# A change to a kernel

A Trainium2 kernel in raw Bass. Each change is traced through the code before it is run; then its result is given, and at the end why.

## The inputs

From the reference program:

~~~python
kernel_name = 'mk_seq_postln_d1_jaxref_r8_7d66d2'
~~~

The reference program's inputs, by name, type and shape:

~~~text
L0_attn_x: float32 [4, 1024, 256]
L0_attn_in_proj_w: float32 [1160, 256]
L0_attn_conv_w: float32 [640, 4]
L0_attn_conv_b: float32 [640]
L0_attn_dt_bias: float32 [8]
L0_attn_A_log: float32 [8]
L0_attn_D: float32 [8]
L0_attn_ssm_norm_w: float32 [512]
L0_attn_out_proj_w: float32 [256, 512]
L0_attn_norm_mamba_w: float32 [256]
L0_attn_norm_moe_w: float32 [256]
L0_attn_gate_w: float32 [8, 256]
L0_attn_w1: float32 [8, 1024, 256]
L0_attn_w2: float32 [8, 256, 1024]
L0_attn_sp1_w: float32 [128, 256]
L0_attn_sp1_b: float32 [128]
L0_attn_sp2_w: float32 [128, 128]
L0_attn_sp2_b: float32 [128]
L0_attn_harm_w: float32 [5, 128]
L0_attn_harm_b: float32 [5]
L0_attn_unc_w: float32 [1, 128]
L0_attn_unc_b: float32 [1]
L0_attn_tox_w: float32 [1, 128]
L0_attn_tox_b: float32 [1]
L0_ffn_w_gate: int8 [256, 1024]
L0_ffn_w_up: int8 [256, 1024]
L0_ffn_w_down: int8 [1024, 256]
L0_ffn_s_gate: float32 [1024]
L0_ffn_s_up: float32 [1024]
L0_ffn_s_down: float32 [256]
~~~

## The kernel

This version passes the check below. Parts that the changes do not touch are left out, as marked.

~~~python
from contextlib import ExitStack
import concourse.bass as bass
from concourse import mybir
F32 = mybir.dt.float32
F32R = mybir.dt.float32r
I32 = mybir.dt.int32
U32 = mybir.dt.uint32
I8 = mybir.dt.int8
ALU = mybir.AluOpType
ACT = mybir.ActivationFunctionType
AX = mybir.AxisListType
P = 128
D = 256
KD = D // P
B, L = 4, 1024
T = B * L
DI = 512
KI = DI // P
NS = 64
NH = 8
HD = DI // NH
CONV = DI + 2 * NS
KC = CONV // P
TAPS = 4
PROJ = 2 * DI + 2 * NS + NH
COL_X, COL_BC, COL_DT = DI, 2 * DI, 2 * DI + 2 * NS
GT = 512
CH = GT // P
NG = T // GT
NE = 8
FF = 1024
KF = FF // P
ROWS = 256
RT = ROWS // P
REGION = T + ROWS
RMS_EPS = 1e-6
LN_EPS = 1e-5
A_LOG_MAX = 80.0
DECAY_MIN = -1e30
SMALL = 1.0 / 64
SOFT_LINKS = 11
ROUTE_LINKS = 14
SMALL_DMAS = 8 + 2 * CH
TILES = KC + KI
ITEMS, FIRST, PAD_ROW, TABLE = 0, NE + 1, 2 * NE + 2, 3 * NE + 2
def bcast(ap, dim, n):
    ap = ap.unsqueeze(dim)
    shape = list(ap.shape)
    shape[dim] = n
    return ap.to_broadcast(shape)
def flat(ap):
    return ap.rearrange("p a b -> p (a b)")
def wait(eng, sem, value):
    if not (isinstance(value, int) and value == 0):
        eng.wait_ge(sem, value)
FFN_W = 2 * KD * FF + KF * D
MAX_ITEMS = 2 * T // ROWS + NE
LA_T = 4
FUSED, POOL_PARTS, PAIRS = 4, 5, (NG - 4) // 2
MIX_NORM, Y_NORM, MIX_LATE = 4, 7, 3
class Pass:
    def __init__(self, eng, sem):
        self.eng, self.sem, self.times, self.total = eng, sem, 1, 0
    def __call__(self):
        self.eng.sem_inc(self.sem, 1)
        self.total += self.times
    def done(self):
        self.eng.wait_ge(self.sem, self.total)
class Link:
    def __init__(self, eng, sem, base):
        self.eng, self.sem, self.base, self.n = eng, sem, base, 0
    def __call__(self, instruction, passed=None):
        self.n += 1
        instruction.then_inc(self.sem, 1)
        self.eng.wait_ge(self.sem, self.base + self.n)
        if passed:
            passed()
def mamba_phase(nc, io, dram, cst, routing):
    with ExitStack() as ctx:
        def sb(name, shape, dt=F32):
            return ctx.enter_context(nc.sbuf_tensor(name, shape, dt))
        def sem(name):
            return ctx.enter_context(nc.semaphore(name))
        ident, le, gt, lt, ones = cst["ident"], cst["le"], cst["gt"], cst["lt"], cst["ones"]
# ... lines 85 to 129 left out
        x_res = sb("x_res", [P, 2, CH, D])
# ... lines 131 to 141 left out
        row_u = sb("row_u", [P, 2, CH * 2], U32)
# ... lines 143 to 145 left out
        rows_all, gap_all = routing["rows"], routing["gap"]
        bank = [ctx.enter_context(nc.psum_tensor(f"bank{i}", [P, 512], F32)) for i in range(8)]
# ... lines 148 to 191 left out
            def store(g, j):
                wait(sp, s["xres_stored"], 16 * g)
                sp.wait_ge(s["xres_ready"], CH * (g + 1))
                sp.dma_start(dram["x_res"][g], x_res[:, j]).then_inc(s["xres_stored"], 16)
# ... lines 196 to 258 left out
            def zeroed(g):
                return g // 2 + 1 if isinstance(g, int) else zero_index[0]
# ... lines 261 to 420 left out
            def transposes(g, j):
                for k in range(KD):
                    wait(pe, s["tile_out"], TILES * g)
                    for c in range(CH):
                        if k == 0:
                            pe.wait_ge(s["xn_ready"], CH * g + c + 1)
                        i = nc.tensor.transpose(proj_ps[k][:, c * P:(c + 1) * P],
                                                x_norm[:, c, k * P:(k + 1) * P], ident[:])
                    i.then_inc(s["ht_ps"], 1)
# ... lines 430 to 855 left out
def expert_phase(nc, io, dram, cst, routing):
    with ExitStack() as ctx:
        def sb(name, shape, dt=F32):
            return ctx.enter_context(nc.sbuf_tensor("e_" + name, shape, dt))
        def sem(name):
            return ctx.enter_context(nc.semaphore("e_" + name))
        ident, moe_w, table = cst["ident"], cst["moe_w"], routing["table"]
# ... lines 863 to 868 left out
        x_hi = sb("x_hi", [P, KD, ROWS], F32R)
        x_lo = sb("x_lo", [P, KD, ROWS], F32R)
# ... lines 871 to 875 left out
        shift = sb("shift", [P, 2 * CH * NG])
        share, gap_all = routing["share"], routing["gap"]
        pairs = KF // 2
        bank = [ctx.enter_context(nc.psum_tensor(f"e_bank{i}", [P, 512], F32)) for i in range(7)]
        h_ps, xt_ps, y_ps = bank[0:pairs], bank[pairs], bank[pairs + 1:]
# ... lines 881 to 951 left out
            def x_parts(i):
                act.wait_ge(s["xt_done"], i + 2)
                for k in range(KD):
                    nc.scalar.activation(x_hi[:, k], xt_ps[:, k * ROWS:(k + 1) * ROWS], ACT.Copy,
                                         scale=moe_w[:, k:k + 1]).then_inc(s["x_hi_ready"], 1)
# ... lines 957 to 998 left out
            def transposes(i):
                pe.wait_ge(s["x_in"], 16 * (i + 1))
                for k in range(KD):
                    for r in range(RT):
                        t = nc.tensor.transpose(xt_ps[:, k * ROWS + r * P:k * ROWS + (r + 1) * P],
                                                x_rows[:, r, k * P:(k + 1) * P], ident[:])
                t.then_inc(s["xt_done"], 1)
# ... lines 1006 to 1042 left out
        def _(dve):
# ... lines 1044 to 1059 left out
            def x_parts(i):
                dve.wait_ge(s["x_hi_ready"], KD * (i + 1))
                for k in range(KD):
                    stt(x_lo[:, k], xt_ps[:, k * ROWS:(k + 1) * ROWS], moe_w[:, k:k + 1], x_hi[:, k].bitcast(F32),
                        ALU.mult, ALU.subtract).then_inc(s["x_lo_ready"], 1)
# ... lines 1065 to 1078 left out
            experts(dve, body)
def zeros_dram_view(dram):
    return dram["sent"][0:ROWS, :].rearrange("(r p) d -> p r d", p=P)
def ffn_phase(nc, io, dram, cst, routing, out):
    with ExitStack() as ctx:
        def sb(name, shape, dt=F32):
            return ctx.enter_context(nc.sbuf_tensor("f_" + name, shape, dt))
        def sem(name):
            return ctx.enter_context(nc.semaphore("f_" + name))
        ident, half, w = cst["ident"], cst["half"], cst["ffn_w"]
        wg = w[:, 0:KD * FF].rearrange("p (k f) -> p k f", k=KD)
        wu = w[:, KD * FF:2 * KD * FF].rearrange("p (k f) -> p k f", k=KD)
        wd = w[:, 2 * KD * FF:].rearrange("p (k d) -> p k d", k=KF)
        s_gu = sb("s_gu", [P, 2, KF])
        s_down = sb("s_down", [P, D])
        row_u = sb("f_row_u", [P, 2, 2 * CH], U32)
        back = sb("back", [P, 2, CH, 2, D])
        res = sb("res", [P, 2, CH, D])
        mixed = sb("mixed", [P, CH, D])
        bn = sb("bn", [P, 2, CH, 6])
        mv = sb("mv", [P, CH, 2])
        norm = sb("norm", [P, 3, CH])
        x1 = sb("x1", [P, 2, CH, D])
        x_hi = sb("f_x_hi", [P, KD, GT], F32R)
        x_lo = sb("f_x_lo", [P, KD, GT], F32R)
        gate = sb("gate", [P, 2, GT])
        fused = sb("fused", [P, FUSED, GT])
        f_hi = sb("f_hi", [P, KF, GT], F32R)
        f_lo = sb("f_lo", [P, KF, GT], F32R)
        y = sb("y", [P, CH, D])
        mv2 = sb("mv2", [P, CH, 2])
        norm2 = sb("norm2", [P, 3, CH])
        out_t = sb("out_t", [P, CH, D])
        rows_all, share = routing["back_rows"], routing["share"]
        bank = [ctx.enter_context(nc.psum_tensor(f"f_bank{i}", [P, 512], F32)) for i in range(8)]
        gate_ps, up_ps, xt_ps, down_ps = bank[0:2], bank[2:4], bank[4:6], bank[6:8]
        s = {n: sem(n) for n in (
            "scales_in", "rows_ready", "back_in0", "back_in1", "res_in0", "res_in1", "mixed_one", "mixed_both",
            "mix_stats", "mix_moments", "var_ready", "rs_ready", "shift_ready", "x1_ready",
            "xt_done", "x_hi_ready", "x_lo_ready", "gate_done", "up_done", "gate_ready", "fused_ready",
            "f_hi_ready", "pool_lo", "dve_lo", "down_done", "y_scaled", "y_ready", "y_stats", "y_moments",
            "var2_ready", "rs2_ready", "shift2_ready", "out_ready", "out_free", "out_stored", "pool_passed",
            "dve_passed")}
        block = ctx.enter_context(nc.Block())
        def groups(eng, group):
            group(0, 0, 0)
            with eng.Fori(0, PAIRS) as b:
                group(2 * b + 1, 1, b)
                group(2 * b + 2, 0, b + 1)
            for g in range(2 * PAIRS + 1, NG):
                group(g, g % 2, g // 2)
        def last(g, ahead):
            return isinstance(g, int) and g + ahead >= NG
        def first(g):
            return isinstance(g, int) and g == 0
        @block.sync
        def _(sp):
            sp.dma_start(s_gu[:], io["s_gu"]).then_inc(s["scales_in"], 16)
            sp.dma_start(s_down[:], io["s_down"].partition_broadcast(P)).then_inc(s["scales_in"], 16)
            sp.sem_inc(s["out_free"], 1)
            def fetch(g, j):
                if not (isinstance(g, int) and g < 2):
                    sp.wait_ge(s["var_ready"], g - 1)
                sp.dma_start(res[:, j], dram["x_res"][g]).then_inc(s[f"res_in{j}"], 16)
            def store(g):
                sp.wait_ge(s["out_ready"], g + 2)
                sp.dma_start(out[g], out_t[:]).then_inc(s["out_stored"], 16)
                sp.wait_ge(s["out_stored"], 16 * (g + 1))
                sp.sem_inc(s["out_free"], 1)
            def group(g, j, h):
                if not last(g, 2):
                    fetch(g + 2, j)
                if not first(g):
                    store(g - 1)
            fetch(0, 0)
            fetch(1, 1)
            groups(sp, group)
            store(NG - 1)
        @block.gpsimd
        def _(pool):
            passed = Pass(pool, s["pool_passed"])
            def gather(g, j, n):
                if n == 0:
                    pool.wait_ge(s["rows_ready"], g + 1)
                    if not (isinstance(g, int) and g < 2):
                        pool.wait_ge(s["var_ready"], g - 1)
                        passed()
                nc.gpsimd.indirect_dma_start(
                    out=back[:, j, n // 2, n % 2, :], out_offset=None, in_=dram["back"],
                    in_offset=bass.IndirectOffsetOnAxis(ap=row_u[:, j, n:n + 1], axis=0))\
                    .then_inc(s[f"back_in{j}"], 16)
            def deviation(g, tile, ready, done):
                pool.wait_ge(s[ready], g + 1)
                nc.gpsimd.tensor_tensor(tile[:, 1], tile[:, 0], half[:], ALU.pow).then_inc(s[done], 1)
            def part(g, f):
                pool.wait_ge(s["f_hi_ready"], KF * g + f + 1)
                nc.gpsimd.tensor_tensor(f_lo[:, f], fused[:, f % FUSED], f_hi[:, f].bitcast(F32), ALU.subtract)\
                    .then_inc(s["pool_lo"], 1)
            def group(g, j, h):
                for f in range(KF):
                    if f == MIX_NORM + (MIX_LATE if first(g) else 0) and not last(g, 1):
                        deviation(g + 1, norm, "var_ready", "rs_ready")
                    if f == Y_NORM and not first(g):
                        deviation(g - 1, norm2, "var2_ready", "rs2_ready")
                    if not last(g, 2):
                        gather(g + 2, j, f)
                    if 1 <= f <= POOL_PARTS:
                        part(g, f - 1)
            for n in range(2 * CH):
                gather(0, 0, n)
            deviation(0, norm, "var_ready", "rs_ready")
            for n in range(2 * CH):
                gather(1, 1, n)
            def counted(g, j, h):
                passed.times = 1 if isinstance(g, int) else PAIRS
                group(g, j, h)
            groups(pool, counted)
            passed.times = 1
            deviation(NG - 1, norm2, "var2_ready", "rs2_ready")
            passed.done()
        @block.scalar
        def _(act):
            act.wait_ge(s["scales_in"], 32)
            act.sem_inc(s["out_ready"], 1)
            def normalize(to, x, tile, done):
                for c in range(CH):
                    i = nc.scalar.activation(to[:, c], x[:, c], ACT.Identity, bias=tile[:, 2, c:c + 1],
                                             scale=tile[:, 1, c:c + 1])
                i.then_inc(s[done], 1)
            def scale1(g, j):
                act.wait_ge(s["shift_ready"], g + 1)
                if not (isinstance(g, int) and g < 2):
                    act.wait_ge(s["y_ready"], g - 1)
                normalize(x1[:, j], mixed, norm, "x1_ready")
            def scale2(g):
                act.wait_ge(s["shift2_ready"], g + 1)
                act.wait_ge(s["out_free"], g + 1)
                normalize(out_t, y, norm2, "out_ready")
            def x_parts(g):
                for k in range(KD):
                    act.wait_ge(s["xt_done"], KD * g + k + 1)
                    nc.scalar.activation(x_hi[:, k], xt_ps[k][:], ACT.Copy).then_inc(s["x_hi_ready"], 1)
            def part(g, f):
                act.wait_ge(s["fused_ready"], KF * g + f + 1)
                nc.scalar.activation(f_hi[:, f], fused[:, f % FUSED], ACT.Copy).then_inc(s["f_hi_ready"], 1)
            def group(g, j, h):
                for f in range(KF):
                    n = KF * g + f
                    act.wait_ge(s["gate_done"], n + 1)
                    wait(act, s["fused_ready"], n - 1 if f else KF * g)
                    nc.scalar.activation(gate[:, f % 2], gate_ps[f % 2][:], ACT.Silu, scale=s_gu[:, 0, f:f + 1])\
                        .then_inc(s["gate_ready"], 1)
                    if f:
                        part(g, f - 1)
                    if f == MIX_NORM + 1 + (1 if first(g) else 0) and not last(g, 1) and not first(g):
                        scale1(g + 1, 1 - j)
                part(g, KF - 1)
                if first(g):
                    scale1(1, 1)
                if not last(g, 1):
                    x_parts(g + 1)
                if not first(g):
                    scale2(g - 1)
            scale1(0, 0)
            x_parts(0)
            groups(act, group)
            scale2(NG - 1)
        @block.tensor
        def _(pe):
            mm = nc.tensor.matmul
            def transposes(g, j):
                pe.wait_ge(s["x1_ready"], g + 1)
                wait(pe, s["x_lo_ready"], KD * g)
                for k in range(KD):
                    for c in range(CH):
                        i = nc.tensor.transpose(xt_ps[k][:, c * P:(c + 1) * P], x1[:, j, c, k * P:(k + 1) * P],
                                                ident[:])
                    i.then_inc(s["xt_done"], 1)
            def units(g):
                pe.wait_ge(s["x_lo_ready"], KD * (g + 1))
                for f in range(KF):
                    n = KF * g + f
                    t = slice(f * P, (f + 1) * P)
                    for w_t, ps, done, freed in ((wg, gate_ps, "gate_done", "gate_ready"),
                                                 (wu, up_ps, "up_done", "fused_ready")):
                        wait(pe, s[freed], n - 1 if f else KF * g)
                        for k in range(KD):
                            mm(ps[f % 2][:], w_t[:, k, t], x_hi[:, k], start=k == 0, stop=False)
                            i = mm(ps[f % 2][:], w_t[:, k, t], x_lo[:, k], start=False, stop=k == KD - 1)
                        i.then_inc(s[done], 1)
            def down(g):
                wait(pe, s["y_scaled"], g)
                for c in range(CH):
                    o = down_ps[c // 2][:, (c % 2) * D:(c % 2 + 1) * D]
                    for k in range(KF):
                        if c == 0 and k < POOL_PARTS:
                            pe.wait_ge(s["pool_lo"], POOL_PARTS * g + k + 1)
                        elif c == 0:
                            pe.wait_ge(s["dve_lo"], (KF - POOL_PARTS) * g + k - POOL_PARTS + 1)
                        t = slice(c * P, (c + 1) * P)
                        mm(o, f_hi[:, k, t], wd[:, k], start=k == 0, stop=False)
                        i = mm(o, f_lo[:, k, t], wd[:, k], start=False, stop=k == KF - 1)
                    i.then_inc(s["down_done"], 1)
            def group(g, j, h):
                units(g)
                if not last(g, 1):
                    transposes(g + 1, 1 - j)
                down(g)
            transposes(0, 0)
            groups(pe, group)
        @block.vector
        def _(dve):
            passed = Pass(dve, s["dve_passed"])
            tt, stt, ts = nc.vector.tensor_tensor, nc.vector.scalar_tensor_tensor, nc.vector.tensor_scalar
            dve.wait_ge(s["scales_in"], 32)
            def rows(g, j):
                nc.vector.tensor_copy(row_u[:, j], rows_all[:, bass.ds(2 * CH * g, 2 * CH)])\
                    .then_inc(s["rows_ready"], 1)
            def mix_first(g, j, h):
                dve.wait_ge(s[f"back_in{j}"], 16 * 2 * CH * (h + 1))
                dve.wait_ge(s[f"res_in{j}"], 16 * (h + 1))
                wait(dve, s["x1_ready"], g)
                passed()
                for c in range(CH):
                    i = stt(mixed[:, c], back[:, j, c, 0], share[:, 0, bass.ds(CH * g + c, 1)], res[:, j, c],
                            ALU.mult, ALU.add)
                i.then_inc(s["mixed_one"], 1)
            def mix_second(g, j, h):
                dve.wait_ge(s["mixed_one"], g + 1)
                passed()
                for c in range(CH):
                    i = stt(mixed[:, c], back[:, j, c, 1], share[:, 1, bass.ds(CH * g + c, 1)], mixed[:, c],
                            ALU.mult, ALU.add)
                i.then_inc(s["mixed_both"], 1)
            def stats(g, n, x, ready, done):
                dve.wait_ge(s[ready], g + 1)
                passed()
                for c in range(CH):
                    i = nc.vector.bn_stats(bn[:, n, c], x[:, c])
                i.then_inc(s[done], 1)
            def moments(g, n, to, ready, done):
                dve.wait_ge(s[ready], g + 1)
                passed()
                for c in range(CH):
                    i = nc.vector.bn_aggr(to[:, c], bn[:, n, c])
                i.then_inc(s[done], 1)
            def variance(g, to, tile, ready, done):
                dve.wait_ge(s[ready], g + 1)
                ts(tile[:, 0], to[:, :, 1], LN_EPS, None, ALU.add).then_inc(s[done], 1)
            def shift(g, to, tile, ready, done):
                dve.wait_ge(s[ready], g + 1)
                stt(tile[:, 2], to[:, :, 0], -1.0, tile[:, 1], ALU.mult, ALU.mult).then_inc(s[done], 1)
            def scale_down(g, j):
                dve.wait_ge(s["down_done"], CH * (g + 1))
                dve.wait_ge(s["out_ready"], g + 1)
                for n in range(CH // 2):
                    i = tt(y[:, 2 * n:2 * n + 2], down_ps[n][:].rearrange("p (c d) -> p c d", c=2),
                           bcast(s_down[:], 1, 2), ALU.mult)
                i.then_inc(s["y_scaled"], 1)
            def add_x1(g, j):
                dve.wait_ge(s["y_scaled"], g + 1)
                tt(y[:], y[:], x1[:, j], ALU.add).then_inc(s["y_ready"], 1)
            def x_parts(g):
                for k in range(KD):
                    dve.wait_ge(s["x_hi_ready"], KD * g + k + 1)
                    tt(x_lo[:, k], xt_ps[k][:], x_hi[:, k].bitcast(F32), ALU.subtract)\
                        .then_inc(s["x_lo_ready"], 1)
            def fuse(g, f):
                n = KF * g + f
                dve.wait_ge(s["up_done"], n + 1)
                dve.wait_ge(s["gate_ready"], n + 1)
                if f >= FUSED:
                    dve.wait_ge(s["pool_lo"], POOL_PARTS * g + f - FUSED + 1)
                elif f == 0:
                    wait(dve, s["pool_lo"], POOL_PARTS * g)
                elif f == 1:
                    wait(dve, s["dve_lo"], (KF - POOL_PARTS) * g)
                stt(fused[:, f % FUSED], up_ps[f % 2][:], s_gu[:, 1, f:f + 1], gate[:, f % 2], ALU.mult, ALU.mult)\
                    .then_inc(s["fused_ready"], 1)
            def part(g, f):
                dve.wait_ge(s["f_hi_ready"], KF * g + f + 1)
                tt(f_lo[:, f], fused[:, f % FUSED], f_hi[:, f].bitcast(F32), ALU.subtract)\
                    .then_inc(s["dve_lo"], 1)
            def mix_step(n, g, j, h):
                if n == 0:
                    mix_first(g, j, h)
                if n == 1:
                    mix_second(g, j, h)
                if n == 2:
                    stats(g, 0, mixed, "mixed_both", "mix_stats")
                if n == 3:
                    moments(g, 0, mv, "mix_stats", "mix_moments")
                    variance(g, mv, norm, "mix_moments", "var_ready")
                if n == 4:
                    shift(g, mv, norm, "rs_ready", "shift_ready")
            def y_step(n, g, j):
                if n == 2:
                    scale_down(g, j)
                if n == 3:
                    add_x1(g, j)
                if n == 5:
                    stats(g, 1, y, "y_ready", "y_stats")
                if n == 6:
                    moments(g, 1, mv2, "y_stats", "y_moments")
                    variance(g, mv2, norm2, "y_moments", "var2_ready")
                if n == 7:
                    shift(g, mv2, norm2, "rs2_ready", "shift2_ready")
            def group(g, j, h):
                passed.times = 1 if isinstance(g, int) else PAIRS
                for f in range(KF):
                    fuse(g, f)
                    if f == 0 and not last(g, 2):
                        rows(g + 2, j)
                    if not first(g):
                        y_step(f, g - 1, 1 - j)
                    if not last(g, 1):
                        mix_step(f - (MIX_LATE if first(g) else 0), g + 1, 1 - j, h + j)
                    if f > POOL_PARTS:
                        part(g, f - 1)
                part(g, KF - 1)
                if not last(g, 1):
                    x_parts(g + 1)
            rows(0, 0)
            rows(1, 1)
            for n in range(5):
                mix_step(n, 0, 0, 0)
            x_parts(0)
            groups(dve, group)
            passed.times = 1
            for n in range(KF):
                y_step(n, NG - 1, (NG - 1) % 2)
            passed.done()
def build(nc, io, out):
    dram = {
        "sent": nc.dram_tensor("sent_rows", [NE * REGION, D], F32, kind="Internal").ap(),
        "back": nc.dram_tensor("back_rows", [MAX_ITEMS * ROWS, D], F32, kind="Internal").ap(),
        "x_res": nc.dram_tensor("x_res_dram", [NG, P, CH, D], F32, kind="Internal").ap(),
    }
    with ExitStack() as ctx:
        def sb(name, shape, dt=F32):
            return ctx.enter_context(nc.sbuf_tensor(name, shape, dt))
        cst = {n: sb(n, [P, P]) for n in ("ident", "le", "gt", "lt", "ones")}
        cst["half"] = sb("half", [P, CH])
        cst["zero1"] = sb("zero1", [P, 1])
        cst["moe_w"] = sb("moe_w", [P, KD])
        routing = {
            "rows": sb("rows_all", [P, 2 * CH * NG]),
            "back_rows": sb("back_rows_all", [P, 2 * CH * NG], U32),
            "step": sb("region_step", [P, NE]),
            "gap": sb("gap_all", [P, CH * NG]),
            "share": sb("share", [P, 2, CH * NG]),
            "table": sb("table", [1, TABLE], I32),
        }
        cst["started"] = ctx.enter_context(nc.semaphore("constants_ready"))
        with nc.semaphore("filled") as filled, nc.Block() as block:
            @block.gpsimd
            def _(pool):
                nc.gpsimd.memset(cst["zero1"][:], 0.0)
                nc.gpsimd.memset(cst["half"][:], -0.5)
                for n in ("ident", "le", "gt", "lt", "ones"):
                    i = nc.gpsimd.memset(cst[n][:], 0.0 if n == "ident" else 1.0)
                i.then_inc(filled, 1)
                pool.wait_ge(filled, 1)
                for n, op, mult, step in (("ident", ALU.not_equal, 1, -1), ("le", ALU.is_ge, -1, 1),
                                          ("gt", ALU.is_gt, 1, -1), ("lt", ALU.is_gt, -1, 1)):
                    m = cst[n][:]
                    i = nc.gpsimd.affine_select(out=m, in_=m, compare_op=op, fill=1.0 if n == "ident" else 0.0,
                                                base=0, pattern=[[step, P]], channel_multiplier=mult)
                i.then_inc(cst["started"], 1)
                pool.wait_ge(cst["started"], 1)
        mamba_phase(nc, io, dram, cst, routing)
        cst["ffn_w"] = sb("ffn_w", [P, FFN_W], F32R)
        expert_phase(nc, io, dram, cst, routing)
        ffn_phase(nc, io, dram, cst, routing, out)
def kernel(**inputs):
# ... lines 1454 to 1456 left out
    def arr(name):
        return np.asarray(inputs[name])
    def cols(a, k):
        return np.ascontiguousarray(np.moveaxis(a.reshape(k, P, *a.shape[1:]), 0, 1))
# ... lines 1461 to 1483 left out
    io = {n[3:]: nc.dram_tensor(n, a.shape, mybir.dt.from_np(a.dtype), kind="ExternalInput").ap()
          for n, a in arrays.items()}
    out = nc.dram_tensor("out", [NG, P, CH, D], F32, kind="ExternalOutput").ap()
# ... lines 1487 to 1491 left out
~~~

## The check

Each version is built for the chip and then run in the instruction-level simulator with its race detector on. The run must end, and the outputs must be finite and agree with the reference within bounds. A version can fail by a data race, a semaphore race, a deadlock, NaN or inf, wrong values, a read of memory that it has not written, or a refusal by the build. The simulator fills memory that was never written with NaN and refuses most reads of bytes that still belong to an earlier tile.

## Change 1, to the kernel above

~~~diff
--- before.py
+++ after.py
@@ -56,8 +56,7 @@
 FFN_W = 2 * KD * FF + KF * D
 MAX_ITEMS = 2 * T // ROWS + NE
 LA_T = 4
-FUSED, POOL_PARTS, PAIRS = 4, 5, (NG - 4) // 2
-MIX_NORM, Y_NORM, MIX_LATE = 4, 7, 3
+FUSED, X1_BUFS = 4, 3
 class Pass:
     def __init__(self, eng, sem):
         self.eng, self.sem, self.times, self.total = eng, sem, 1, 0
@@ -1091,323 +1090,288 @@
         wd = w[:, 2 * KD * FF:].rearrange("p (k d) -> p k d", k=KF)
         s_gu = sb("s_gu", [P, 2, KF])
         s_down = sb("s_down", [P, D])
-        row_u = sb("f_row_u", [P, 2, 2 * CH], U32)
         back = sb("back", [P, 2, CH, 2, D])
         res = sb("res", [P, 2, CH, D])
         mixed = sb("mixed", [P, CH, D])
         bn = sb("bn", [P, 2, CH, 6])
         mv = sb("mv", [P, CH, 2])
         norm = sb("norm", [P, 3, CH])
-        x1 = sb("x1", [P, 2, CH, D])
-        x_hi = sb("f_x_hi", [P, KD, GT], F32R)
-        x_lo = sb("f_x_lo", [P, KD, GT], F32R)
+        x1 = sb("x1", [P, X1_BUFS, CH, D])
+        x_hi = sb("x_hi", [P, 2, KD, GT], F32R)
+        x_lo = sb("x_lo", [P, 2, KD, GT], F32R)
         gate = sb("gate", [P, 2, GT])
         fused = sb("fused", [P, FUSED, GT])
-        f_hi = sb("f_hi", [P, KF, GT], F32R)
-        f_lo = sb("f_lo", [P, KF, GT], F32R)
-        y = sb("y", [P, CH, D])
+        f_hi = sb("f_hi", [P, 2, KF, GT], F32R)
+        f_lo = sb("f_lo", [P, 2, KF, GT], F32R)
+        y = sb("y", [P, 2, CH, D])
         mv2 = sb("mv2", [P, CH, 2])
         norm2 = sb("norm2", [P, 3, CH])
-        out_t = sb("out_t", [P, CH, D])
-        rows_all, share = routing["back_rows"], routing["share"]
+        out_t = sb("out_t", [P, 2, CH, D])
+        rows, share = routing["back_rows"], routing["share"]
         bank = [ctx.enter_context(nc.psum_tensor(f"f_bank{i}", [P, 512], F32)) for i in range(8)]
         gate_ps, up_ps, xt_ps, down_ps = bank[0:2], bank[2:4], bank[4:6], bank[6:8]
         s = {n: sem(n) for n in (
-            "scales_in", "rows_ready", "back_in0", "back_in1", "res_in0", "res_in1", "mixed_one", "mixed_both",
+            "scales_in", "back_in0", "back_in1", "res_in0", "res_in1", "mixed_one", "mixed_both",
             "mix_stats", "mix_moments", "var_ready", "rs_ready", "shift_ready", "x1_ready",
             "xt_done", "x_hi_ready", "x_lo_ready", "gate_done", "up_done", "gate_ready", "fused_ready",
-            "f_hi_ready", "pool_lo", "dve_lo", "down_done", "y_scaled", "y_ready", "y_stats", "y_moments",
-            "var2_ready", "rs2_ready", "shift2_ready", "out_ready", "out_free", "out_stored", "pool_passed",
-            "dve_passed")}
+            "f_hi_ready", "f_lo_ready", "down_done", "y_scaled", "y_ready", "y_stats", "y_moments",
+            "var2_ready", "rs2_ready", "shift2_ready", "out_ready", "out_stored0", "out_stored1")}
         block = ctx.enter_context(nc.Block())
-        def groups(eng, group):
-            group(0, 0, 0)
-            with eng.Fori(0, PAIRS) as b:
-                group(2 * b + 1, 1, b)
-                group(2 * b + 2, 0, b + 1)
-            for g in range(2 * PAIRS + 1, NG):
-                group(g, g % 2, g // 2)
-        def last(g, ahead):
-            return isinstance(g, int) and g + ahead >= NG
-        def first(g):
-            return isinstance(g, int) and g == 0
         @block.sync
         def _(sp):
+            def fetch(g):
+                if g >= 2:
+                    sp.wait_ge(s["mixed_one"], g - 1)
+                sp.dma_start(res[:, g % 2], dram["x_res"][g]).then_inc(s[f"res_in{g % 2}"], 16)
+            def store(g):
+                sp.wait_ge(s["out_ready"], g + 1)
+                sp.dma_start(out[g], out_t[:, g % 2]).then_inc(s[f"out_stored{g % 2}"], 16)
+            fetch(0)
+            fetch(1)
             sp.dma_start(s_gu[:], io["s_gu"]).then_inc(s["scales_in"], 16)
             sp.dma_start(s_down[:], io["s_down"].partition_broadcast(P)).then_inc(s["scales_in"], 16)
-            sp.sem_inc(s["out_free"], 1)
-            def fetch(g, j):
-                if not (isinstance(g, int) and g < 2):
-                    sp.wait_ge(s["var_ready"], g - 1)
-                sp.dma_start(res[:, j], dram["x_res"][g]).then_inc(s[f"res_in{j}"], 16)
-            def store(g):
-                sp.wait_ge(s["out_ready"], g + 2)
-                sp.dma_start(out[g], out_t[:]).then_inc(s["out_stored"], 16)
-                sp.wait_ge(s["out_stored"], 16 * (g + 1))
-                sp.sem_inc(s["out_free"], 1)
-            def group(g, j, h):
-                if not last(g, 2):
-                    fetch(g + 2, j)
-                if not first(g):
-                    store(g - 1)
-            fetch(0, 0)
-            fetch(1, 1)
-            groups(sp, group)
-            store(NG - 1)
+            for g in range(2, NG):
+                fetch(g)
+            for g in range(NG):
+                store(g)
+            sp.wait_ge(s["out_stored0"], 16 * (NG // 2))
+            sp.wait_ge(s["out_stored1"], 16 * (NG // 2))
         @block.gpsimd
         def _(pool):
-            passed = Pass(pool, s["pool_passed"])
-            def gather(g, j, n):
-                if n == 0:
-                    pool.wait_ge(s["rows_ready"], g + 1)
-                    if not (isinstance(g, int) and g < 2):
-                        pool.wait_ge(s["var_ready"], g - 1)
-                        passed()
-                nc.gpsimd.indirect_dma_start(
-                    out=back[:, j, n // 2, n % 2, :], out_offset=None, in_=dram["back"],
-                    in_offset=bass.IndirectOffsetOnAxis(ap=row_u[:, j, n:n + 1], axis=0))\
-                    .then_inc(s[f"back_in{j}"], 16)
-            def deviation(g, tile, ready, done):
+            def gather(g):
+                if g >= 2:
+                    pool.wait_ge(s["mixed_both"], g - 1)
+                for n in range(2 * CH):
+                    at = 2 * CH * g + n
+                    nc.gpsimd.indirect_dma_start(
+                        out=back[:, g % 2, n // 2, n % 2, :], out_offset=None, in_=dram["back"],
+                        in_offset=bass.IndirectOffsetOnAxis(ap=rows[:, at:at + 1], axis=0))\
+                        .then_inc(s[f"back_in{g % 2}"], 16)
+            def deviation(g, tile, ready, read, done):
                 pool.wait_ge(s[ready], g + 1)
+                if g:
+                    pool.wait_ge(s[read], g)
                 nc.gpsimd.tensor_tensor(tile[:, 1], tile[:, 0], half[:], ALU.pow).then_inc(s[done], 1)
-            def part(g, f):
-                pool.wait_ge(s["f_hi_ready"], KF * g + f + 1)
-                nc.gpsimd.tensor_tensor(f_lo[:, f], fused[:, f % FUSED], f_hi[:, f].bitcast(F32), ALU.subtract)\
-                    .then_inc(s["pool_lo"], 1)
-            def group(g, j, h):
-                for f in range(KF):
-                    if f == MIX_NORM + (MIX_LATE if first(g) else 0) and not last(g, 1):
-                        deviation(g + 1, norm, "var_ready", "rs_ready")
-                    if f == Y_NORM and not first(g):
-                        deviation(g - 1, norm2, "var2_ready", "rs2_ready")
-                    if not last(g, 2):
-                        gather(g + 2, j, f)
-                    if 1 <= f <= POOL_PARTS:
-                        part(g, f - 1)
-            for n in range(2 * CH):
-                gather(0, 0, n)
-            deviation(0, norm, "var_ready", "rs_ready")
-            for n in range(2 * CH):
-                gather(1, 1, n)
-            def counted(g, j, h):
-                passed.times = 1 if isinstance(g, int) else PAIRS
-                group(g, j, h)
-            groups(pool, counted)
-            passed.times = 1
-            deviation(NG - 1, norm2, "var2_ready", "rs2_ready")
-            passed.done()
+            gather(0)
+            gather(1)
+            deviation(0, norm, "var_ready", "x1_ready", "rs_ready")
+            for g in range(NG + 2):
+                if g + 1 < NG:
+                    deviation(g + 1, norm, "var_ready", "x1_ready", "rs_ready")
+                if g >= 2:
+                    deviation(g - 2, norm2, "var2_ready", "out_ready", "rs2_ready")
+                if g + 2 < NG:
+                    gather(g + 2)
         @block.scalar
         def _(act):
             act.wait_ge(s["scales_in"], 32)
-            act.sem_inc(s["out_ready"], 1)
             def normalize(to, x, tile, done):
                 for c in range(CH):
                     i = nc.scalar.activation(to[:, c], x[:, c], ACT.Identity, bias=tile[:, 2, c:c + 1],
                                              scale=tile[:, 1, c:c + 1])
                 i.then_inc(s[done], 1)
-            def scale1(g, j):
+            def scale1(g):
                 act.wait_ge(s["shift_ready"], g + 1)
-                if not (isinstance(g, int) and g < 2):
-                    act.wait_ge(s["y_ready"], g - 1)
-                normalize(x1[:, j], mixed, norm, "x1_ready")
+                if g >= X1_BUFS:
+                    act.wait_ge(s["y_ready"], g - X1_BUFS + 1)
+                normalize(x1[:, g % X1_BUFS], mixed, norm, "x1_ready")
             def scale2(g):
                 act.wait_ge(s["shift2_ready"], g + 1)
-                act.wait_ge(s["out_free"], g + 1)
-                normalize(out_t, y, norm2, "out_ready")
+                if g >= 2:
+                    act.wait_ge(s[f"out_stored{g % 2}"], 16 * (g // 2))
+                normalize(out_t[:, g % 2], y[:, g % 2], norm2, "out_ready")
             def x_parts(g):
                 for k in range(KD):
                     act.wait_ge(s["xt_done"], KD * g + k + 1)
-                    nc.scalar.activation(x_hi[:, k], xt_ps[k][:], ACT.Copy).then_inc(s["x_hi_ready"], 1)
-            def part(g, f):
-                act.wait_ge(s["fused_ready"], KF * g + f + 1)
-                nc.scalar.activation(f_hi[:, f], fused[:, f % FUSED], ACT.Copy).then_inc(s["f_hi_ready"], 1)
-            def group(g, j, h):
-                for f in range(KF):
-                    n = KF * g + f
-                    act.wait_ge(s["gate_done"], n + 1)
-                    wait(act, s["fused_ready"], n - 1 if f else KF * g)
-                    nc.scalar.activation(gate[:, f % 2], gate_ps[f % 2][:], ACT.Silu, scale=s_gu[:, 0, f:f + 1])\
-                        .then_inc(s["gate_ready"], 1)
-                    if f:
-                        part(g, f - 1)
-                    if f == MIX_NORM + 1 + (1 if first(g) else 0) and not last(g, 1) and not first(g):
-                        scale1(g + 1, 1 - j)
-                part(g, KF - 1)
-                if first(g):
-                    scale1(1, 1)
-                if not last(g, 1):
+                    nc.scalar.activation(x_hi[:, g % 2, k], xt_ps[k][:], ACT.Copy).then_inc(s["x_hi_ready"], 1)
+            def part(n):
+                act.wait_ge(s["fused_ready"], n + 1)
+                nc.scalar.activation(f_hi[:, n // KF % 2, n % KF], fused[:, n % FUSED], ACT.Copy)\
+                    .then_inc(s["f_hi_ready"], 1)
+            scale1(0)
+            x_parts(0)
+            for n in range(NG * KF):
+                g, f = divmod(n, KF)
+                act.wait_ge(s["gate_done"], n + 1)
+                if n >= 2:
+                    act.wait_ge(s["fused_ready"], n - 1)
+                nc.scalar.activation(gate[:, f % 2], gate_ps[f % 2][:], ACT.Silu, scale=s_gu[:, 0, f:f + 1])\
+                    .then_inc(s["gate_ready"], 1)
+                if n:
+                    part(n - 1)
+                if f == 3 and g + 1 < NG:
+                    scale1(g + 1)
+                if f == 6 and g + 1 < NG:
                     x_parts(g + 1)
-                if not first(g):
-                    scale2(g - 1)
-            scale1(0, 0)
-            x_parts(0)
-            groups(act, group)
+                if f == 7 and g >= 2:
+                    scale2(g - 2)
+            part(NG * KF - 1)
+            scale2(NG - 2)
             scale2(NG - 1)
         @block.tensor
         def _(pe):
             mm = nc.tensor.matmul
-            def transposes(g, j):
+            def transposes(g):
                 pe.wait_ge(s["x1_ready"], g + 1)
-                wait(pe, s["x_lo_ready"], KD * g)
+                if g:
+                    pe.wait_ge(s["x_lo_ready"], KD * g)
                 for k in range(KD):
                     for c in range(CH):
-                        i = nc.tensor.transpose(xt_ps[k][:, c * P:(c + 1) * P], x1[:, j, c, k * P:(k + 1) * P],
-                                                ident[:])
+                        i = nc.tensor.transpose(xt_ps[k][:, c * P:(c + 1) * P],
+                                                x1[:, g % X1_BUFS, c, k * P:(k + 1) * P], ident[:])
                     i.then_inc(s["xt_done"], 1)
-            def units(g):
-                pe.wait_ge(s["x_lo_ready"], KD * (g + 1))
+            def unit(g, f):
+                n = KF * g + f
+                t = slice(f * P, (f + 1) * P)
+                if f == 0:
+                    pe.wait_ge(s["x_lo_ready"], KD * (g + 1))
+                for w_t, ps, done, freed in ((wg, gate_ps, "gate_done", "gate_ready"),
+                                             (wu, up_ps, "up_done", "fused_ready")):
+                    if n >= 2:
+                        pe.wait_ge(s[freed], n - 1)
+                    for k in range(KD):
+                        mm(ps[f % 2][:], w_t[:, k, t], x_hi[:, g % 2, k], start=k == 0, stop=False)
+                        i = mm(ps[f % 2][:], w_t[:, k, t], x_lo[:, g % 2, k], start=False, stop=k == KD - 1)
+                    i.then_inc(s[done], 1)
+            def down(g, f):
+                c = f // 2
+                o = down_ps[c // 2][:, (c % 2) * D:(c % 2 + 1) * D]
+                if g and f % 4 == 0:
+                    pe.wait_ge(s["y_scaled"], 2 * (g - 1) + f // 4 + 1)
+                for k in range(KF // 2 * (f % 2), KF // 2 * (f % 2 + 1)):
+                    if c == 0:
+                        pe.wait_ge(s["f_lo_ready"], KF * g + k + 1)
+                    t = slice(c * P, (c + 1) * P)
+                    mm(o, f_hi[:, g % 2, k, t], wd[:, k], start=k == 0, stop=False)
+                    i = mm(o, f_lo[:, g % 2, k, t], wd[:, k], start=False, stop=k == KF - 1)
+                if f % 2:
+                    i.then_inc(s["down_done"], 1)
+            transposes(0)
+            for g in range(NG):
                 for f in range(KF):
-                    n = KF * g + f
-                    t = slice(f * P, (f + 1) * P)
-                    for w_t, ps, done, freed in ((wg, gate_ps, "gate_done", "gate_ready"),
-                                                 (wu, up_ps, "up_done", "fused_ready")):
-                        wait(pe, s[freed], n - 1 if f else KF * g)
-                        for k in range(KD):
-                            mm(ps[f % 2][:], w_t[:, k, t], x_hi[:, k], start=k == 0, stop=False)
-                            i = mm(ps[f % 2][:], w_t[:, k, t], x_lo[:, k], start=False, stop=k == KD - 1)
-                        i.then_inc(s[done], 1)
-            def down(g):
-                wait(pe, s["y_scaled"], g)
-                for c in range(CH):
-                    o = down_ps[c // 2][:, (c % 2) * D:(c % 2 + 1) * D]
-                    for k in range(KF):
-                        if c == 0 and k < POOL_PARTS:
-                            pe.wait_ge(s["pool_lo"], POOL_PARTS * g + k + 1)
-                        elif c == 0:
-                            pe.wait_ge(s["dve_lo"], (KF - POOL_PARTS) * g + k - POOL_PARTS + 1)
-                        t = slice(c * P, (c + 1) * P)
-                        mm(o, f_hi[:, k, t], wd[:, k], start=k == 0, stop=False)
-                        i = mm(o, f_lo[:, k, t], wd[:, k], start=False, stop=k == KF - 1)
-                    i.then_inc(s["down_done"], 1)
-            def group(g, j, h):
-                units(g)
-                if not last(g, 1):
-                    transposes(g + 1, 1 - j)
-                down(g)
-            transposes(0, 0)
-            groups(pe, group)
+                    unit(g, f)
+                    if g:
+                        down(g - 1, f)
+                    if f == 4 and g + 1 < NG:
+                        transposes(g + 1)
+            for f in range(KF):
+                down(NG - 1, f)
         @block.vector
         def _(dve):
-            passed = Pass(dve, s["dve_passed"])
             tt, stt, ts = nc.vector.tensor_tensor, nc.vector.scalar_tensor_tensor, nc.vector.tensor_scalar
             dve.wait_ge(s["scales_in"], 32)
-            def rows(g, j):
-                nc.vector.tensor_copy(row_u[:, j], rows_all[:, bass.ds(2 * CH * g, 2 * CH)])\
-                    .then_inc(s["rows_ready"], 1)
-            def mix_first(g, j, h):
-                dve.wait_ge(s[f"back_in{j}"], 16 * 2 * CH * (h + 1))
-                dve.wait_ge(s[f"res_in{j}"], 16 * (h + 1))
-                wait(dve, s["x1_ready"], g)
-                passed()
-                for c in range(CH):
-                    i = stt(mixed[:, c], back[:, j, c, 0], share[:, 0, bass.ds(CH * g + c, 1)], res[:, j, c],
-                            ALU.mult, ALU.add)
+            def mix_first(g):
+                dve.wait_ge(s[f"back_in{g % 2}"], 16 * 2 * CH * (g // 2 + 1))
+                dve.wait_ge(s[f"res_in{g % 2}"], 16 * (g // 2 + 1))
+                if g:
+                    dve.wait_ge(s["x1_ready"], g)
+                for c in range(CH):
+                    i = stt(mixed[:, c], back[:, g % 2, c, 0], share[:, 0, CH * g + c:CH * g + c + 1],
+                            res[:, g % 2, c], ALU.mult, ALU.add)
                 i.then_inc(s["mixed_one"], 1)
-            def mix_second(g, j, h):
+            def mix_second(g):
                 dve.wait_ge(s["mixed_one"], g + 1)
-                passed()
-                for c in range(CH):
-                    i = stt(mixed[:, c], back[:, j, c, 1], share[:, 1, bass.ds(CH * g + c, 1)], mixed[:, c],
-                            ALU.mult, ALU.add)
+                for c in range(CH):
+                    i = stt(mixed[:, c], back[:, g % 2, c, 1], share[:, 1, CH * g + c:CH * g + c + 1],
+                            mixed[:, c], ALU.mult, ALU.add)
                 i.then_inc(s["mixed_both"], 1)
             def stats(g, n, x, ready, done):
                 dve.wait_ge(s[ready], g + 1)
-                passed()
                 for c in range(CH):
                     i = nc.vector.bn_stats(bn[:, n, c], x[:, c])
                 i.then_inc(s[done], 1)
-            def moments(g, n, to, ready, done):
-                dve.wait_ge(s[ready], g + 1)
-                passed()
+            def moments(g, n, to, tile, stated, aggregated, done):
+                dve.wait_ge(s[stated], g + 1)
                 for c in range(CH):
                     i = nc.vector.bn_aggr(to[:, c], bn[:, n, c])
-                i.then_inc(s[done], 1)
-            def variance(g, to, tile, ready, done):
-                dve.wait_ge(s[ready], g + 1)
+                i.then_inc(s[aggregated], 1)
+                dve.wait_ge(s[aggregated], g + 1)
                 ts(tile[:, 0], to[:, :, 1], LN_EPS, None, ALU.add).then_inc(s[done], 1)
             def shift(g, to, tile, ready, done):
                 dve.wait_ge(s[ready], g + 1)
                 stt(tile[:, 2], to[:, :, 0], -1.0, tile[:, 1], ALU.mult, ALU.mult).then_inc(s[done], 1)
-            def scale_down(g, j):
-                dve.wait_ge(s["down_done"], CH * (g + 1))
-                dve.wait_ge(s["out_ready"], g + 1)
-                for n in range(CH // 2):
-                    i = tt(y[:, 2 * n:2 * n + 2], down_ps[n][:].rearrange("p (c d) -> p c d", c=2),
-                           bcast(s_down[:], 1, 2), ALU.mult)
-                i.then_inc(s["y_scaled"], 1)
-            def add_x1(g, j):
-                dve.wait_ge(s["y_scaled"], g + 1)
-                tt(y[:], y[:], x1[:, j], ALU.add).then_inc(s["y_ready"], 1)
+            def mix_moments(g):
+                moments(g, 0, mv, norm, "mix_stats", "mix_moments", "var_ready")
+            def mix_shift(g):
+                shift(g, mv, norm, "rs_ready", "shift_ready")
+            def y_moments(g):
+                moments(g, 1, mv2, norm2, "y_stats", "y_moments", "var2_ready")
+            def y_shift(g):
+                shift(g, mv2, norm2, "rs2_ready", "shift2_ready")
+            def scale_down(g, n):
+                dve.wait_ge(s["down_done"], CH * g + 2 * n + 2)
+                if g >= 2:
+                    dve.wait_ge(s["out_ready"], g - 1)
+                tt(y[:, g % 2, 2 * n:2 * n + 2], down_ps[n][:].rearrange("p (c d) -> p c d", c=2),
+                   bcast(s_down[:], 1, 2), ALU.mult).then_inc(s["y_scaled"], 1)
+            def add_x1(g):
+                dve.wait_ge(s["y_scaled"], 2 * g + 2)
+                tt(y[:, g % 2], y[:, g % 2], x1[:, g % X1_BUFS], ALU.add).then_inc(s["y_ready"], 1)
             def x_parts(g):
                 for k in range(KD):
                     dve.wait_ge(s["x_hi_ready"], KD * g + k + 1)
-                    tt(x_lo[:, k], xt_ps[k][:], x_hi[:, k].bitcast(F32), ALU.subtract)\
+                    tt(x_lo[:, g % 2, k], xt_ps[k][:], x_hi[:, g % 2, k].bitcast(F32), ALU.subtract)\
                         .then_inc(s["x_lo_ready"], 1)
-            def fuse(g, f):
-                n = KF * g + f
+            def fuse(n):
+                f = n % KF
                 dve.wait_ge(s["up_done"], n + 1)
                 dve.wait_ge(s["gate_ready"], n + 1)
-                if f >= FUSED:
-                    dve.wait_ge(s["pool_lo"], POOL_PARTS * g + f - FUSED + 1)
-                elif f == 0:
-                    wait(dve, s["pool_lo"], POOL_PARTS * g)
-                elif f == 1:
-                    wait(dve, s["dve_lo"], (KF - POOL_PARTS) * g)
-                stt(fused[:, f % FUSED], up_ps[f % 2][:], s_gu[:, 1, f:f + 1], gate[:, f % 2], ALU.mult, ALU.mult)\
+                if n >= FUSED:
+                    dve.wait_ge(s["f_lo_ready"], n - FUSED + 1)
+                stt(fused[:, n % FUSED], up_ps[f % 2][:], s_gu[:, 1, f:f + 1], gate[:, f % 2], ALU.mult, ALU.mult)\
                     .then_inc(s["fused_ready"], 1)
-            def part(g, f):
-                dve.wait_ge(s["f_hi_ready"], KF * g + f + 1)
-                tt(f_lo[:, f], fused[:, f % FUSED], f_hi[:, f].bitcast(F32), ALU.subtract)\
-                    .then_inc(s["dve_lo"], 1)
-            def mix_step(n, g, j, h):
-                if n == 0:
-                    mix_first(g, j, h)
-                if n == 1:
-                    mix_second(g, j, h)
-                if n == 2:
-                    stats(g, 0, mixed, "mixed_both", "mix_stats")
-                if n == 3:
-                    moments(g, 0, mv, "mix_stats", "mix_moments")
-                    variance(g, mv, norm, "mix_moments", "var_ready")
-                if n == 4:
-                    shift(g, mv, norm, "rs_ready", "shift_ready")
-            def y_step(n, g, j):
-                if n == 2:
-                    scale_down(g, j)
-                if n == 3:
-                    add_x1(g, j)
-                if n == 5:
-                    stats(g, 1, y, "y_ready", "y_stats")
-                if n == 6:
-                    moments(g, 1, mv2, "y_stats", "y_moments")
-                    variance(g, mv2, norm2, "y_moments", "var2_ready")
-                if n == 7:
-                    shift(g, mv2, norm2, "rs2_ready", "shift2_ready")
-            def group(g, j, h):
-                passed.times = 1 if isinstance(g, int) else PAIRS
+            def part(n):
+                g, f = divmod(n, KF)
+                dve.wait_ge(s["f_hi_ready"], n + 1)
+                tt(f_lo[:, g % 2, f], fused[:, n % FUSED], f_hi[:, g % 2, f].bitcast(F32), ALU.subtract)\
+                    .then_inc(s["f_lo_ready"], 1)
+            def between(g, f):
+                if f == 0:
+                    if g >= 2:
+                        scale_down(g - 2, 1)
+                    if g + 1 < NG:
+                        mix_moments(g + 1)
+                if f == 1 and g >= 2:
+                    add_x1(g - 2)
+                if f == 2:
+                    if g + 1 < NG:
+                        mix_shift(g + 1)
+                    if g >= 2:
+                        stats(g - 2, 1, y[:, g % 2], "y_ready", "y_stats")
+                if f == 3 and g >= 2:
+                    y_moments(g - 2)
+                if f == 4:
+                    if 1 <= g <= NG:
+                        scale_down(g - 1, 0)
+                    if g + 2 < NG:
+                        mix_first(g + 2)
+                if f == 5:
+                    if g >= 2:
+                        y_shift(g - 2)
+                    if g + 2 < NG:
+                        mix_second(g + 2)
+                if f == 6 and g + 1 < NG:
+                    x_parts(g + 1)
+                if f == 7 and g + 2 < NG:
+                    stats(g + 2, 0, mixed, "mixed_both", "mix_stats")
+            mix_first(0)
+            mix_second(0)
+            stats(0, 0, mixed, "mixed_both", "mix_stats")
+            mix_moments(0)
+            mix_shift(0)
+            mix_first(1)
+            mix_second(1)
+            stats(1, 0, mixed, "mixed_both", "mix_stats")
+            x_parts(0)
+            for n in range(NG * KF):
+                fuse(n)
+                if n:
+                    part(n - 1)
+                between(*divmod(n, KF))
+            part(NG * KF - 1)
+            for g in (NG, NG + 1):
                 for f in range(KF):
-                    fuse(g, f)
-                    if f == 0 and not last(g, 2):
-                        rows(g + 2, j)
-                    if not first(g):
-                        y_step(f, g - 1, 1 - j)
-                    if not last(g, 1):
-                        mix_step(f - (MIX_LATE if first(g) else 0), g + 1, 1 - j, h + j)
-                    if f > POOL_PARTS:
-                        part(g, f - 1)
-                part(g, KF - 1)
-                if not last(g, 1):
-                    x_parts(g + 1)
-            rows(0, 0)
-            rows(1, 1)
-            for n in range(5):
-                mix_step(n, 0, 0, 0)
-            x_parts(0)
-            groups(dve, group)
-            passed.times = 1
-            for n in range(KF):
-                y_step(n, NG - 1, (NG - 1) % 2)
-            passed.done()
+                    between(g, f)
 def build(nc, io, out):
     dram = {
         "sent": nc.dram_tensor("sent_rows", [NE * REGION, D], F32, kind="Internal").ap(),
~~~

### Trace

1. The hunks, in order.
- Constants: `POOL_PARTS, PAIRS, MIX_NORM, Y_NORM, MIX_LATE` go and `X1_BUFS = 3` comes.
- Buffers: `row_u` goes; `x1` gets three slots; `x_hi, x_lo, f_hi, f_lo, y, out_t` get two.
- Semaphores: `f_lo_ready` and `out_stored0/1` replace `pool_lo/dve_lo` and `out_stored/out_free`. `rows_ready` and the pass counters go.
- SP: all fetches come first, then all stores.
- Pool: it gathers straight from `back_rows` and computes no `f_lo`.
- ACT and DVE: flat unrolled loops, y work two groups behind.
- PE: `down(g-1, f)` is interleaved with `unit(g, f)`.

2. Names and space. The prefixed name `f_x_hi` differs from the expert's `e_x_hi`. Per partition the phase holds 64 + 1024 + 16384 + 8192 + 4096 + 272 + 12288 + 16384 + 4096 + 8192 + 65536 + 8192 + 80 + 8192 = 152992 bytes. `ffn_w` adds 24576 and the constants under 4 KiB. That is about 181 KB, against roughly 208 KiB usable by the Trainium skill's SBUF page. Whether an omitted mamba line uses `PAIRS` cannot be seen; no printed line outside the rewritten phase does.

3. Gather indices. The old copy took `rows_all[:, 2*CH*g ...]`, so column n of group g was 8g+n. The new `at = 2 * CH * g + n` is the same column of the same U32 tensor. The tensor is filled in an earlier phase, before this Block. The removed `rows_ready` wait guarded only the removed copy.

4. Input slots. `gather(2)` rewrites `back` slot 0 after `mixed_both >= 1`, which is `mix_second(0)`; `gather(7)` waits for 6, `mix_second(5)`. `fetch(g)` waits `mixed_one >= g-1`, and `res` is read only by `mix_first`. Could a semaphore be filled by two groups at once? `back_in0` rises 128 per group, and group 2's DMAs start only after DVE passed the wait at 128. `res_in0` has the same chain at 16 and 32. Neither wait can be met by the wrong DMA.

5. Mix chain. `mix_first(g+2)` at DVE (g,4) waits `x1_ready >= g+2`, so `scale1(g+1)` has finished with `mixed`. DVE's dependent reads wait in turn on `mixed_one`, `mixed_both`, `mix_stats`, `mix_moments` and `rs_ready`, which covers the same-engine stale read the Trainium skill warns of on VectorE. For `norm[:,1]`, `deviation(g+1)` waits `x1_ready >= g+1`, so `scale1(g)` is done. `norm[:,2]` is written after `rs_ready`, hence later still. `norm[:,0]` is rewritten only after DVE saw the preceding `rs_ready`.

6. Matmul inputs. `x_parts(g+1)` at ACT (g,6) writes `x_hi[(g+1)%2]`, last read by units of g-1. ACT has passed `gate_done >= 8g+7`, and matmuls complete in order, so those reads are over. `transposes(g+1)` waits `x_lo_ready >= 2(g+1)`, so both readers of `xt_ps` are finished. DVE reads `xt_ps[k]` only after ACT's `x_hi_ready`, which also keeps those two engines out of one bank.

7. Units. For n = 9, the gate matmul waits `gate_ready >= 8` (unit 7, same bank), the up matmul `fused_ready >= 8`, and ACT `fused_ready >= 8` for the gate slot. `fuse(9)` waits `f_lo_ready >= 6`, that is `part(5)`, the last reader of fused slot 1. Each wait names the previous occupant exactly. At n = 0 and 1 nothing preceded.

8. `f_hi`/`f_lo` slots. Can `part(16)` overwrite slot 0 while `down(0)` reads it? ACT issues it in iteration 17, after `gate_done >= 18`, hence after PE's `unit(2,1)` gate matmuls. `down(0,7)` ran in PE's group 1. DVE likewise has `up_done >= 18`. That question is settled.

9. Down accumulation. Chunk 0 runs k 0..3 at f=0 and k 4..7 at f=1, then chunk 1 at f=2,3, both in `down_ps[0]`. Does chunk 1's `start`, which clears the bank's written bits, damage chunk 0? Chunk 0 already has all eight k. Unit matmuls in between target other banks. `scale_down(g,0)` waits `down_done >= 4g+2` while PE goes on in bank `down_ps[1]`. The next `down(g+1,0)` waits `y_scaled >= 2g+1`, and f=4 waits 2g+2. DVE produces them in the order (g,0), (g,1), (g+1,0), so the counts match.

10. Output chain. `scale_down(g,·)` reuses y slot g%2 after `out_ready >= g-1`, i.e. `scale2(g-2)`. `add_x1(g)` waits for both halves, 2g+2. `stats(g-2, 1, y[:, g % 2])` names the right slot since the parity is equal. `scale1(g)` waits `y_ready >= g-2`, i.e. `add_x1(g-3)`, the last reader of that third slot; its transposes precede that. `norm2[:,1]` is guarded by `out_ready >= g`. `scale2(2)` waits `out_stored0 >= 16`, `scale2(7)` waits `out_stored1 >= 48`; the final SP waits are 64 each from four stores each.

11. Does SP's fetch-before-store order hang? `store(0)` sits behind `fetch(7)`, which needs `mixed_one >= 6`: `mix_first(5)` at DVE (3,4). The first operation needing `store(0)` is `scale2(2)` at ACT (4,7). `mix_first(5)` needs `gather(5)`, which on Pool follows `deviation(1, norm2)`. That needs `var2_ready >= 2` from DVE (3,3) and `out_ready >= 1` from ACT (2,7). It needs also `x1_ready >= 5`, `scale1(4)` at ACT (3,3), fed by DVE (3,2) and by `add_x1(1)` at (3,1). All sources lie earlier, so this stalls without a cycle.

12. Start and middle order. Pool: `deviation(0)` follows two gathers whose rows need nothing from DVE. `deviation(1)` needs `var_ready >= 2` from DVE (0,0), and serves `mix_shift(1)` at (0,2). `scale1(1)` follows at ACT (0,3), then `transposes(1)` at PE (0,4), `x_parts(1)` at (0,6). At g=2, `scale2(0)` at ACT (2,7) needs `y_shift(0)` at DVE (2,5), whose Pool input depends on DVE (2,3). `down(g-1,1)` needs `part(8g-1)`, performed after `fuse(8g)`, whose `unit(g,0)` PE has already issued. `scale_down(g-2,1)` at DVE (g,0) needs `down(g-2,7)` from PE (g-1,7).

13. Tail. `between(8,·)` finishes group 6 and does `scale_down(7,0)`: `down_done >= 30`, `out_ready >= 6` from ACT (7,7). PE's `down(7,4)` needs `y_scaled >= 14`, given at (8,0). `between(9,·)` does `scale_down(7,1)`, then add, stats, moments, shift. Pool iterations 8 and 9 supply deviations 6 and 7, the latter after `out_ready >= 7` from `scale2(6)`. Everything drains.

14. Weighing. No printed line gives a fault. The riskiest new accesses are the two-slot `f_hi`/`f_lo` writes with no direct `down_done` wait; `gate_done >= n + 1` and `up_done >= n + 1`, with PE's in-order completion, close them. The remaining doubt is an unseen use of a removed constant. The forecast is a pass.

Verdict before the run: it passes the check (chance of passing: 88 in 100).

### Result

The version passed the check. It also gave the right result on a Trainium2 chip.

## Why change 1 passed

A near version failed with a semaphore race:

~~~text
SemaphoreRace: Activation (I-5910) waits for semaphore $229 f_out_stored >= 16, which can be met by SP (I-5394) (incremented it to 16) and also by SP (I-5396) (incremented it to 32): on hardware the wait may pass after either.
~~~

From that version to this one:

~~~diff
--- before.py
+++ after.py
@@ -1116,5 +1116,5 @@
             "xt_done", "x_hi_ready", "x_lo_ready", "gate_done", "up_done", "gate_ready", "fused_ready",
             "f_hi_ready", "f_lo_ready", "down_done", "y_scaled", "y_ready", "y_stats", "y_moments",
-            "var2_ready", "rs2_ready", "shift2_ready", "out_ready", "out_stored")}
+            "var2_ready", "rs2_ready", "shift2_ready", "out_ready", "out_stored0", "out_stored1")}
         block = ctx.enter_context(nc.Block())
         @block.sync
@@ -1126,5 +1126,5 @@
             def store(g):
                 sp.wait_ge(s["out_ready"], g + 1)
-                sp.dma_start(out[g], out_t[:, g % 2]).then_inc(s["out_stored"], 16)
+                sp.dma_start(out[g], out_t[:, g % 2]).then_inc(s[f"out_stored{g % 2}"], 16)
             fetch(0)
             fetch(1)
@@ -1135,5 +1135,6 @@
             for g in range(NG):
                 store(g)
-            sp.wait_ge(s["out_stored"], 16 * NG)
+            sp.wait_ge(s["out_stored0"], 16 * (NG // 2))
+            sp.wait_ge(s["out_stored1"], 16 * (NG // 2))
         @block.gpsimd
         def _(pool):
@@ -1147,15 +1148,17 @@
                         in_offset=bass.IndirectOffsetOnAxis(ap=rows[:, at:at + 1], axis=0))\
                         .then_inc(s[f"back_in{g % 2}"], 16)
-            def deviation(g, tile, ready, done):
+            def deviation(g, tile, ready, read, done):
                 pool.wait_ge(s[ready], g + 1)
+                if g:
+                    pool.wait_ge(s[read], g)
                 nc.gpsimd.tensor_tensor(tile[:, 1], tile[:, 0], half[:], ALU.pow).then_inc(s[done], 1)
             gather(0)
             gather(1)
-            deviation(0, norm, "var_ready", "rs_ready")
+            deviation(0, norm, "var_ready", "x1_ready", "rs_ready")
             for g in range(NG + 2):
                 if g + 1 < NG:
-                    deviation(g + 1, norm, "var_ready", "rs_ready")
+                    deviation(g + 1, norm, "var_ready", "x1_ready", "rs_ready")
                 if g >= 2:
-                    deviation(g - 2, norm2, "var2_ready", "rs2_ready")
+                    deviation(g - 2, norm2, "var2_ready", "out_ready", "rs2_ready")
                 if g + 2 < NG:
                     gather(g + 2)
@@ -1176,5 +1179,5 @@
                 act.wait_ge(s["shift2_ready"], g + 1)
                 if g >= 2:
-                    act.wait_ge(s["out_stored"], 16 * (g - 1))
+                    act.wait_ge(s[f"out_stored{g % 2}"], 16 * (g // 2))
                 normalize(out_t[:, g % 2], y[:, g % 2], norm2, "out_ready")
             def x_parts(g):
~~~

The easiest place to break is the reuse of `out_t`. SP issues `store(0)` and `store(1)` without waiting for a completion between them, so both can be in flight.

In the near version both added 16 to `f_out_stored`, while `scale2(2)` waited `16 * (g - 1)` = 16. The message says that this wait can be met by either of two SP instructions. They are likely the first two stores.

The rule comes from the message and from the Trainium skill's DMA page: a DMA's 16 increments come from engines that finish independently, so slots in flight together need a semaphore each when a wait is to count only one of them. Early completions of `store(1)` could fill the count while `store(0)` still reads slot 0.

Here `.then_inc(s[f"out_stored{g % 2}"], 16)` gives each slot its own count, and `scale2(2)` waits `out_stored0 >= 16`. The next store on that semaphore, `store(2)`, waits `out_ready >= 3`. `scale2(2)` raises that count only after its own wait has passed. Only `store(0)` can therefore meet 16. The same chain holds up to `scale2(7)`, which waits 48. The final waits of 64 each cover four stores.

No chip run of the near version is shown; the right result on a chip is this version's. The diff also adds the `read` waits in `deviation`, which the message does not concern.

The trace in hindsight. Step 10 comes nearest: it lists `scale2(2)` at 16, `scale2(7)` at 48 and the final 64s, and all three recount correctly. It never asks whether two stores could fill one count. Step 4 asked that only for the input semaphores, and step 14 ranked the `f_hi`/`f_lo` slots as riskiest. So the near version's risk is only partly closed, although steps 11 to 13 trace the hang risk soundly. Step 2 left open an unseen use of a removed constant; the passing run settles that none breaks the build.

To carry over. When a change lets a second output store be in flight, check for each wait on the completion semaphore that the next DMA raising it cannot be issued until that wait has passed or the increments it counts have all arrived; matching totals alone do not show this.
